# Image and text transformer layer with linear attention and routed experts

A Trainium2 kernel in raw Bass, and a series of changes to it. Each change is traced through the code, then its result is given.

The kernel embeds 2304 image patches in 18 units, adds text and class rows, and runs linear attention and routing over 32 image pairs before the expert products over sorted tiles. Each engine walks its own stream of steps, and named semaphores carry the order between engines. PE multiplies float32r high and low parts: ACT writes the high parts and DVE the low parts (DVE makes both for the position rows), and the patch units pass through a ring of three slots in `xp_hi` and `xp_lo`. The biases of the key and output projections are kept in `bias_bf` as three bfloat16 parts on partitions 0, 64 and 96, and PE adds them by a matmul with `ones_bf` over all 128 partitions. Pool makes these parts from `bias_s` in a chain in which every instruction raises `bias_step` and is waited for before the next one issues.

## The inputs

The reference program's inputs, by name, type and shape:

~~~text
x: float32 [64, 3, 96, 96]
txt: float32 [64, 77, 256]
L0_tok_W: float32 [256, 768]
L0_tok_b: float32 [256]
L0_tok_cls_token: float32 [1, 1, 256]
L0_tok_pos_enc: float32 [1, 37, 256]
L0_attn_Wq: float32 [256, 256]
L0_attn_bq: float32 [256]
L0_attn_Wk: float32 [256, 256]
L0_attn_bk: float32 [256]
L0_attn_Wv: float32 [256, 256]
L0_attn_bv: float32 [256]
L0_attn_Wo: float32 [256, 256]
L0_attn_bo: float32 [256]
L0_ffn_gate_w: float32 [8, 256]
L0_ffn_w_gate: float32 [8, 128, 256]
L0_ffn_w_up: float32 [8, 128, 256]
L0_ffn_w_down: float32 [8, 256, 128]
~~~

## The kernel

This version passes the check below. Parts that the changes do not touch are left out, as marked.

~~~python
from contextlib import ExitStack
import numpy as np
import concourse.bass as bass
from concourse import mybir
F32 = mybir.dt.float32
F32R = mybir.dt.float32r
BF16 = mybir.dt.bfloat16
I32 = mybir.dt.int32
U32 = mybir.dt.uint32
ALU = mybir.AluOpType
ACT = mybir.ActivationFunctionType
AX_X = mybir.AxisListType.X
P = 128
IMAGES = 64
PAIRS = IMAGES // 2
PATCHES = 36
CLS_AT = PATCHES
TXT = 77
TOK = PATCHES + 1 + TXT
TOKENS = IMAGES * TOK
D = 256
KC = D // P
FEAT = 768
FC = FEAT // P
HEADS = 16
DH = D // HEADS
HPC = P // DH
KVW = P + HPC
EXPERTS = 8
INNER = 128
REGION = TOKENS + P
ROW = D + 4
SHIFT, GAIN, ID = D, D + 1, D + 2
QW = 256
PT = IMAGES * PATCHES // P
POS_TILES = 9
SEL_W = P + PATCHES + 1
POS_N, POS_LOW = PATCHES + 3, 64
POS_K = POS_LOW + 48
TILES = (TOKENS + EXPERTS * (P - 1)) // P
NO_TOKEN = 1 << 20
LN_EPS = 1e-5
Z_EPS = 1e-6
CONSTS = {
# ... lines 45 to 47 left out
CONST_W = sum(w for _, w in CONSTS.values())
SLOT_W = TILES * EXPERTS + TILES
ROW_SETS = [range(0, 1), range(1, 2), range(2, 3), range(3, 4), range(4, 6), *(range(n, min(n + 3, 32)) for n in range(6, 32, 3))]
KGW = D + EXPERTS
BIAS_O, BIAS_K, BIAS_W = 0, KGW, 2 * KGW
BIAS_ROWS, BIAS_ONE, BIAS_R = (0, 64, 96), 32, 112
X_RING = 3
class Turn:
    def __init__(self, m, c, unroll=4):
        self.m, self.c, self.unroll, self.fixed = m, c, unroll, isinstance(m, int)
        self.n = unroll * m + c
    def __add__(self, k):
        return Turn(self.m, self.c + k, self.unroll)
    def __sub__(self, k):
        return Turn(self.m, self.c - k, self.unroll)
    def had(self, back):
        return not self.fixed or self.n - back >= 0
    def within(self, count):
        return not self.fixed or 0 <= self.n < count
    def upto(self, back=0, per=1):
        return per * (self.n - back + 1)
    def slot(self, ring):
        return self.c % ring
    def rounds(self, ring, back=0):
        return self.m * (self.unroll // ring) + (self.c - back) // ring + 1
def build(nc, x, txt, w_tok, pos, wq, bq, wkgv, wo, wo_rows, bias, bv, bo_col, wgu, wdown, ids, consts, slots, out):
    scratch = nc.dram_tensor("sorted_rows", (EXPERTS * REGION + P, ROW), F32, kind="Internal").ap()
    with ExitStack() as ctx:
        def sb(name, shape, dt=F32, at=ctx):
            return at.enter_context(nc.sbuf_tensor(name, shape, dt))
        def parts(name, shape, at=ctx):
            return sb(name + "_hi", shape, F32R, at), sb(name + "_lo", shape, F32R, at)
        def ps(name, shape):
            return ctx.enter_context(nc.psum_tensor(name, shape, F32))
        def sem(name):
            return ctx.enter_context(nc.semaphore(name))
# ... lines 84 to 91 left out
        bv_s = sb("bv_s", [P, D])
        bias_bf = sb("bias_bf", [P, BIAS_W], BF16)
        z_eps = sb("z_eps", [P, 1])
        one_neg = sb("one_neg", [P, 1])
# ... lines 96 to 134 left out
        with ExitStack() as room:
            xp_hi, xp_lo = parts("xp", [P, X_RING, FC, P], room)
            posb = sb("posb", [P, POS_TILES, D], at=room)
            pos_s = sb("pos_s", [POS_K, SEL_W + D], at=room)
            pos_r = sb("pos_r", [POS_K, SEL_W + D], F32R, room)
            w_tok_hi, w_tok_lo = parts("w_tok", [P, FC, D], room)
            bias_s = sb("bias_s", [BIAS_R, BIAS_W], at=room)
            bo_s = sb("bo_s", [P, KC, BIAS_R], at=room)
            average = sb("average", [P, P], at=room)
        with ExitStack() as room:
# ... lines 145 to 184 left out
        X_UNIT = FC * P
        sizes = [4 * X_UNIT, FC * D, KC * (KGW + D), KC * D, KC * KGW, KC * D]
        starts = [sum(sizes[:n]) for n in range(len(sizes) + 1)]
        assert starts[-1] <= staging.shape[1]
        x_in, w_tok_raw, wkgv_raw, wq_raw, wo_raw, wo_rows_s = (staging[:, a:b] for a, b in zip(starts, starts[1:]))
        gate_c = wkgv_raw.rearrange("p (k w) -> p k w", k=KC)[:, :, D:KGW]
        wo_gate = wo_raw.rearrange("p (k w) -> p k w", k=KC)[:, :, D:]
        GU, DOWN = KC * 2 * INNER, D
        expert_raw = rows_all[:, 0:TILES // 2, :].rearrange("p t w -> p (t w)")[:, 0:EXPERTS * (GU + DOWN)]
        RAW_PAIRS = -(-EXPERTS * (GU + DOWN) // (2 * ROW))
# ... lines 195 to 200 left out
        b_a, b_y = (b_w[:, 0, :], b_w[:, 1, :]), (b_att[:, 0, :], b_att[:, 1, :])
        gate_mean, wo_gates, bo_gate = b_v[:, 0:EXPERTS], b_v[:, EXPERTS:3 * EXPERTS], b_v[0:BIAS_R, 3 * EXPERTS:4 * EXPERTS]
        def rank_bank(p):
            bank = b_att[:, 0, :] if p < PAIRS - 3 else (b_v, b_t, b_v)[p - PAIRS + 3]
            return bank[0:TOK, KC * KVW:KC * KVW + 2 * EXPERTS]
        region_ends, region_end = b_kg[0:1, 0, 0:EXPERTS], b_kg[0:EXPERTS, 1, 0:1]
        tile_ends = b_att[0:1, 0, 0:2 * EXPERTS]
        def b_tile(banks, t, width, start=0):
            return banks[t.slot(2)][:, start:start + width]
# ... lines 210 to 230 left out
        patches_ready = sem("patches_ready")
        patch_in = [sem(f"patch_in{k}") for k in range(len(ROW_SETS))]
        s_in = [sem(f"s_in{k}") for k in range(2)]
        stats1_done = sem("stats1_done")
# ... lines 235 to 267 left out
        kg_done = sem("kg_done")
        bias_step = sem("bias_step")
        s_bias = sem("s_bias")
        bo_gate_ready = sem("bo_gate_ready")
        gate_part_ready = sem("gate_part_ready")
        logits_ready = sem("logits_ready")
# ... lines 274 to 305 left out
        SMALL_DMAS, WEIGHT_DMAS = 2, 5
        CONST_DMAS = 3
        EXPERT_LOAD = 16
        STEPS_B = range(-5, TILES + 3)
        GU_STEP, DOWN_STEP = 18, 26
        EXPERTS_AT = 18
        def ahead(eng, value):
            return value if isinstance(value, int) else eng.to_reg(value)
        def straight(steps, step):
            for i in steps:
                step(Turn(0, i))
# ... lines 317 to 340 left out
        def pos_bank(n):
            return (b_w[:, 0, :], b_w[:, 1, :], b_t[:, :], b_v[:, :], b_kg[:, 1, :])[n]
        def patch_bank(t):
            bank = (b_att, b_kg)[(t.c // 2) % 2]
            return bank[:, t.c % 2, 0:D]
        block = ctx.enter_context(nc.Block())
        @block.sync
        def _(sp):
            def load_unit(u):
                k = u.slot(4)
                if u.had(4):
                    sp.wait_ge(x_lo_ready, u.upto(4))
                sp.dma_start(x_in[:, k * X_UNIT:(k + 1) * X_UNIT], x[bass.ds(u.n, 1)]).then_inc(x_loaded[k], 16)
            def load_text(n):
                p = Turn(0, n)
                if p.had(2):
                    sp.wait_ge(mv1_ready, p.upto(2))
                sp.dma_start(rows_all[CLS_AT + 1:TOK, 2 * n:2 * n + 2, 0:D],
                             txt[:, 2 * n:2 * n + 2]).then_inc(s_in[p.slot(2)], 16)
# ... lines 360 to 365 left out
            def cls_rows(n):
                half = slice(n * IMAGES // 2, (n + 1) * IMAGES // 2)
                sp.dma_start(rows_all[CLS_AT:CLS_AT + 1, half, 0:D],
                             cls_row[:].rearrange("p (a d) -> p a d", a=1).to_broadcast([1, IMAGES // 2, D])
                             ).then_inc(s_cls_rows, 16)
            W_HALF = FC // 2 * D
# ... lines 372 to 421 left out
            for n in range(6, EXPERTS_AT):
                if n < len(ROW_SETS):
                    patch_rows(n)
                load_text(n)
# ... lines 426 to 459 left out
        def _(pool):
            G = nc.gpsimd
# ... lines 462 to 516 left out
                for b in range(2):
                    G.indirect_dma_start(
                        out=scratch[0:EXPERTS * REGION, :],
                        out_offset=bass.IndirectOffsetOnAxis(ap=place[:, k, b:b + 1], axis=0),
                        in_=rows[:, k, b, :], in_offset=None).then_inc(scattered[k], 16)
            def step(i):
                if 0 <= i - 3:
                    rstd2_of(i - 3)
                if 0 <= i - 4:
                    scatter(i - 4)
                if 0 <= i + 2 < PAIRS:
                    rstd1_of(i + 2)
                if 0 <= i - 3:
                    top_value(i - 3)
                    count_chosen(i - 3)
            done = [0]
            def bias_link(ins):
                ins.then_inc(bias_step, 1)
                done[0] += 1
                pool.wait_ge(bias_step, done[0])
            def bias_parts(columns):
                for r, first in enumerate(BIAS_ROWS):
                    below = slice(first, BIAS_R)
                    whole, part = bias_s[below, columns], bias_bf[below, columns]
                    bias_link(G.tensor_copy(part, whole))
                    if r < 2:
                        rest = slice(BIAS_ROWS[r + 1], BIAS_R)
                        bias_link(G.tensor_tensor(bias_s[rest, columns], bias_s[rest, columns], bias_bf[rest, columns], ALU.subtract))
            bias_link(G.memset(bias_s[:], 0.0))
            bias_link(G.memset(bias_bf[BIAS_ROWS[1]:], 0.0))
            bias_link(G.memset(bias_s[BIAS_ONE:BIAS_ONE + 1, BIAS_K:BIAS_K + D], 1.0))
            pool.wait_ge(s_bias, 16 * len(BIAS_ROWS))
            bias_parts(slice(BIAS_K, BIAS_W))
            bias_parts(slice(0, D))
            pool.wait_ge(bo_gate_ready, 1)
            bias_parts(slice(D, BIAS_K))
            step(-2)
            step(-1)
            pool.wait_ge(s_const, 16 * CONST_DMAS)
            pool.wait_ge(s_posb, 2)
            pool.wait_ge(patches_ready, PT)
            for i in range(PAIRS + 1):
                step(i)
            count_chosen(PAIRS - 2)
            rstd2_of(PAIRS - 2)
            top_value(PAIRS - 2)
            scatter(PAIRS - 3)
            rstd2_of(PAIRS - 1)
            count_chosen(PAIRS - 1)
            top_value(PAIRS - 1)
            scatter(PAIRS - 2)
            scatter(PAIRS - 1)
            def tile_step(j):
                if (j - 1).within(TILES):
                    t = j - 1
                    until, until2 = ahead(pool, 16 * t.rounds(4)), ahead(pool, 16 * t.rounds(4, 4))
                    pool.wait_ge(s_prep, 1)
                    pool.wait_ge(row_loaded[t.slot(4)], until)
                    if t.had(4):
                        pool.wait_ge(stored[t.slot(4)], until2)
# ... lines 577 to 591 left out
        def _(act):
            S = nc.scalar
            def unit(u):
                k = u.slot(4)
                act.wait_ge(x_loaded[k], 16 * u.rounds(4))
                if u.had(X_RING):
                    act.wait_ge(unit_done, u.upto(X_RING))
                S.copy(xp_hi[:, u.slot(X_RING)].rearrange("p f n -> p (f n)"), x_in[:, k * X_UNIT:(k + 1) * X_UNIT]).then_inc(x_hi_ready, 1)
            def turned():
                return b_t[:, 0:4 * TOK].rearrange("p (k t) -> p k t", k=KC)
            def gate_up_high(e):
                act.wait_ge(s_expert_w, 32 * EXPERTS)
                at = e * (GU + DOWN)
                S.copy(wgu_hi[:, e].rearrange("p k d -> p (k d)"), expert_raw[:, at:at + GU]).then_inc(gu_hi_ready, 1)
            def down_high(n):
                for e in (2 * n, 2 * n + 1):
                    at = e * (GU + DOWN) + GU
                    last = S.copy(wdown_hi[:, e], expert_raw[:, at:at + DOWN])
                last.then_inc(down_hi_ready, 2)
            def attention_high(p):
                act.wait_ge(turn_attn_done, p + 1)
                if p >= 1:
                    act.wait_ge(wo_done, p)
                S.copy(attnT_hi[:], turned()).then_inc(attnT_hi_ready, 1)
            def tanh(p):
                act.wait_ge(top_n_ready, p + 1)
                if p >= 2:
                    act.wait_ge(field_step, 5 * (p - 1))
                S.activation(tanh_top[:, p % 2, :], top_n[:, p % 2, :], ACT.Tanh, scale=0.5).then_inc(tanh_ready, 1)
            def normalised(p):
# ... lines 622 to 624 left out
                for b in range(2):
                    last = S.activation(xn[:, b, :], rows_all[0:TOK, 2 * p + b, 0:D], ACT.Identity,
                                        bias=shift1[:, p % 8, b:b + 1], scale=rstd1[:, p % 8, b:b + 1])
                last.then_inc(xn_ready, 1)
            def keys(p):
# ... lines 630 to 633 left out
                if p >= 1:
                    act.wait_ge(k_ready, p)
                S.activation(k_exp[:], b_kg[0:TOK, :, 0:D], ACT.Exp, bias=one_neg[0:TOK, :]).then_inc(kv_parts, 1)
            def denominators(p):
                act.wait_ge(apply_done, p + 1)
                if p >= 1:
                    act.wait_ge(z_done, p)
                heads = b_att[0:TOK, :, 0:KC * KVW].rearrange("p b (k w) -> p b k w", k=KC)
                S.activation(den[:].rearrange("p b (k h) -> p b k h", k=KC), heads[:, :, :, P:KVW], ACT.Identity,
                             bias=z_eps[0:TOK, :]).then_inc(den_done, 1)
            def tokens_high(p):
                act.wait_ge(turn_done, p + 1)
                if p >= 2:
                    act.wait_ge(q_done, p - 1)
                S.copy(xnT_hi[:, p % 2, :, 0:2 * TOK], turned()).then_inc(xnT_hi_ready, 1)
            def queries(p):
# ... lines 650 to 652 left out
                for c in range(KC):
                    at = b_w[:, c, 0:2 * TOK]
                    S.activation(q_exp[:, c, :], at, ACT.Exp, bias=bq_s[:, c:c + 1])
                    last = S.activation(q_relu[:, c, :], at, ACT.Relu, bias=bq_s[:, c:c + 1])
                last.then_inc(q_parts, 1)
            def step(i):
                if 0 <= i - 2:
                    attention_high(i - 2)
                if 0 <= i - 4:
                    tanh(i - 4)
                if 0 <= i + 1 < PAIRS:
                    normalised(i + 1)
                if GU_STEP <= i < GU_STEP + EXPERTS:
                    gate_up_high(i - GU_STEP)
                if DOWN_STEP <= i < DOWN_STEP + EXPERTS // 2:
                    down_high(i - DOWN_STEP)
                if 0 <= i:
                    keys(i)
                if 0 <= i - 1:
                    denominators(i - 1)
                if 0 <= i + 1 < PAIRS:
                    tokens_high(i + 1)
                if 0 <= i:
                    queries(i)
            def w_tok_part(h, arrived):
                half, at = slice(h * FC // 2, (h + 1) * FC // 2), slice(h * FC // 2 * D, (h + 1) * FC // 2 * D)
                act.wait_ge(arrived, 16)
                S.copy(w_tok_hi[:, half].rearrange("p f d -> p (f d)"), w_tok_raw[:, at]).then_inc(w_hi, 1)
            def positions(n):
                act.wait_ge(pos_done, n + 2)
                S.copy(posb[:, 2 * n:2 * n + 2].rearrange("p t d -> p (t d)"), pos_bank(n)).then_inc(posb_ready, 1)
            def positions_last():
                act.wait_ge(pos_done, 1)
                S.copy(posb[:, POS_TILES - 1], pos_bank(4)[:, 0:D]).then_inc(posb_ready, 1)
                S.copy(cls_row[:], pos_bank(4)[0:1, D:2 * D]).then_inc(posb_ready, 1)
            def weight_high(n):
                act.wait_ge(s_weights, 16 * WEIGHT_DMAS)
                act.wait_ge(gate_step, (1, 2, 2)[n])
                raw, hi = ((wkgv_raw, wkgv_hi), (wq_raw, wq_hi), (wo_raw, wo_hi))[n]
                S.copy(hi[:].rearrange("p k d -> p (k d)"), raw).then_inc(weight_hi, 1)
            act.wait_ge(bias_step, 1)
            for row in BIAS_ROWS:
                act.dma_start(bias_s[row:row + 1, :], bias).then_inc(s_bias, 16)
            w_tok_part(0, s_tokw)
            unit(Turn(0, 0))
            w_tok_part(1, s_tokw2)
            unit(Turn(0, 1))
            positions_last()
            positions(0)
            unit(Turn(0, 2))
            positions(1)
            positions(2)
            unit(Turn(0, 3))
            positions(3)
            for n in range(4, PT):
                unit(Turn(0, n))
                if 12 <= n < 15:
                    weight_high(n - 12)
            act.wait_ge(s_small, 16 * SMALL_DMAS)
            step(-1)
            for i in range(PAIRS):
                step(i)
            attention_high(PAIRS - 2)
            tanh(PAIRS - 4)
            denominators(PAIRS - 1)
            tanh(PAIRS - 3)
            attention_high(PAIRS - 1)
            tanh(PAIRS - 2)
            tanh(PAIRS - 1)
            zero_tails(act, range(EXPERTS // 2, EXPERTS))
            S.activation(silu_ahead[:], bq_s[:, 0:1], ACT.Silu)
            def tile_step(j):
# ... lines 725 to 728 left out
                if (j + 2).within(TILES):
                    t = j + 2
                    act.wait_ge(turn_x_done, t.upto())
                    S.copy(xsT_hi[:, t.slot(4)], b_tile(b_x, t, KC * P).rearrange("p (k t) -> p k t", k=KC)).then_inc(xsT_hi_ready, 1)
                if (j - 1).within(TILES):
                    t = j - 1
                    act.wait_ge(turn_a_done, t.upto())
                    if t.had(2):
                        act.wait_ge(down_done, t.upto(2))
                    S.copy(actT_hi[:, t.slot(2)], b_tile(b_a, t, P)).then_inc(actT_hi_ready, 1)
                if (j + 4).within(TILES):
                    t = j + 4
                    until = ahead(act, t.upto())
                    act.wait_ge(s_small, 16)
                    act.wait_ge(affine_ready, until)
                    S.activation(xs[:, t.slot(4)], rows_all[:, bass.ds(t.n, 1), 0:D], ACT.Identity,
                                 bias=affine[:, t.slot(4), 0:1], scale=affine[:, t.slot(4), 1:2]).then_inc(xs_ready, 1)
            straight(STEPS_B, tile_step)
        @block.vector
        def _(dve):
            V = nc.vector
            def low(to, whole, high):
                return V.tensor_tensor(to, whole, high.bitcast(F32), ALU.subtract)
            V.memset(tail_rows[:, 0:ID], 0.0)
            V.memset(tail_rows[:, ID:].bitcast(I32), NO_TOKEN)
            V.memset(half_neg[:], -0.5)
            V.memset(one_neg[:], -1.0)
            V.memset(z_eps[:], Z_EPS)
            V.memset(average[:], 1.0 / D)
            V.memset(ones_bf[:], 1.0).then_inc(s_prep, 1)
            def w_tok_part(h):
                half, at = slice(h * FC // 2, (h + 1) * FC // 2), slice(h * FC // 2 * D, (h + 1) * FC // 2 * D)
                dve.wait_ge(w_hi, h + 1)
                low(w_tok_lo[:, half].rearrange("p f d -> p (f d)"), w_tok_raw[:, at],
                    w_tok_hi[:, half].rearrange("p f d -> p (f d)")).then_inc(w_lo, 1)
            def position():
                for k in range(2):
                    V.memset(xnT_hi[:, k, :, 2 * TOK:].bitcast(F32), 0.0)
                    last = V.memset(xnT_lo[:, k, :, 2 * TOK:].bitcast(F32), 0.0)
                last.then_inc(s_posb, 1)
                dve.wait_ge(s_pos, 16)
                V.tensor_copy(pos_r[:], pos_s[:]).then_inc(pos_split, 1)
                dve.wait_ge(pos_split, 1)
                low(pos_r[POS_LOW:, SEL_W:], pos_s[POS_LOW:, SEL_W:], pos_r[POS_LOW:, SEL_W:]).then_inc(pos_split, 1)
            def tables():
                dve.wait_ge(s_const, 16 * CONST_DMAS)
                V.tensor_copy(earlier[:], con["c_earlier"])
                for k in range(2):
                    last = V.tensor_copy(so_far[:, k], con["c_region"].rearrange("p (b e) -> p b e", b=2))
                last.then_inc(s_posb, 1)
            def patches_out(t):
                dve.wait_ge(unit_done, t.upto())
                if t.n < POS_TILES:
                    dve.wait_ge(posb_ready, t.n // 2 + 3 if t.n < POS_TILES - 1 else 1)
                V.tensor_tensor(patch_out[:, t.n], patch_bank(t), posb[:, t.n % POS_TILES], ALU.add).then_inc(patches_ready, 1)
            def unit(u):
                k = u.slot(4)
                dve.wait_ge(x_hi_ready, u.upto())
                low(xp_lo[:, u.slot(X_RING)].rearrange("p f n -> p (f n)"), x_in[:, k * X_UNIT:(k + 1) * X_UNIT],
                    xp_hi[:, u.slot(X_RING)].rearrange("p f n -> p (f n)")).then_inc(x_lo_ready, 1)
                if u.had(2):
                    patches_out(u - 2)
# ... lines 791 to 798 left out
            def turned():
                return b_t[:, 0:4 * TOK].rearrange("p (k t) -> p k t", k=KC)
            def stats_1(p):
                for k, pairs in enumerate(ROW_SETS):
                    if p == pairs[0]:
                        dve.wait_ge(patch_in[k], 16 * len(row_pieces(pairs)))
                if p == 0:
                    dve.wait_ge(s_cls_rows, 16)
# ... lines 807 to 812 left out
            def tokens_low(p):
                dve.wait_ge(xnT_hi_ready, p + 1)
                low(xnT_lo[:, p % 2, :, 0:2 * TOK], turned(), xnT_hi[:, p % 2, :, 0:2 * TOK]).then_inc(xnT_lo_ready, 1)
            def attention_low(p):
                dve.wait_ge(attnT_hi_ready, p + 1)
                low(attnT_lo[:], turned(), attnT_hi[:]).then_inc(attnT_lo_ready, 1)
# ... lines 819 to 826 left out
            def queries(p):
                dve.wait_ge(q_parts, p + 1)
                if p >= 1:
                    dve.wait_ge(apply_done, p)
                V.scalar_tensor_tensor(qT[:], q_exp[:], 1.0, q_relu[:], ALU.min, ALU.add).then_inc(q_ready, 1)
            def keys(p):
                dve.wait_ge(kv_parts, p + 1)
                if p >= 1:
                    dve.wait_ge(kvm_done, p)
                V.scalar_tensor_tensor(k_sb[:], k_exp[:], 1.0, b_kg[0:TOK, :, 0:D], ALU.min, ALU.max).then_inc(k_ready, 1)
# ... lines 837 to 858 left out
            def stats_2(p):
                dve.wait_ge(h2_ready, p + 1)
                if p >= 4:
                    dve.wait_ge(rstd2_step, 5 * (p - 3))
                stats(lambda b: rows[:, p % 4, b, 0:D], stats2, mv2[:, p % 4], stats2_done, mv2_ready, p)
# ... lines 864 to 908 left out
            def gate_up_low(e):
                at = e * (GU + DOWN)
                dve.wait_ge(gu_hi_ready, e + 1)
                low(wgu_lo[:, e].rearrange("p k d -> p (k d)"), expert_raw[:, at:at + GU],
                    wgu_hi[:, e].rearrange("p k d -> p (k d)")).then_inc(gu_lo_ready, 1)
# ... lines 914 to 919 left out
            def step(i):
                if 0 <= i - 1:
                    masked(i - 1)
                if 0 <= i - 4:
                    places(i - 4)
                if 0 <= i - 2:
                    attention_low(i - 2)
                if 0 <= i - 1:
                    queries(i - 1)
                if 0 <= i + 2 < PAIRS:
                    stats_1(i + 2)
                if GU_STEP < i <= GU_STEP + EXPERTS:
                    gate_up_low(i - GU_STEP - 1)
                if DOWN_STEP < i <= DOWN_STEP + EXPERTS // 2:
                    down_low(i - DOWN_STEP - 1)
                if 0 <= i - 3:
                    route(i - 3)
                if 0 <= i:
                    keys(i)
                    values(i)
                if 0 <= i - 2:
                    residual(i - 2)
                    gate_logits(i - 2)
                if 0 <= i - 1:
                    attention(i - 1)
                if 0 <= i + 1 < PAIRS:
                    tokens_low(i + 1)
                if 0 <= i - 2:
                    stats_2(i - 2)
            def gate_centred():
                dve.wait_ge(gate_pe, 1)
                V.tensor_tensor(gate_c, gate_c, gate_mean.rearrange("p (k e) -> p k e", k=1).to_broadcast([P, KC, EXPERTS]),
                                ALU.subtract).then_inc(gate_step, 1)
            def gate_columns():
                dve.wait_ge(gate_pe, 2)
                dve.wait_ge(s_bias, 16 * len(BIAS_ROWS))
                V.tensor_copy(wo_gate, wo_gates.rearrange("p (k e) -> p k e", k=KC)).then_inc(gate_step, 1)
                V.tensor_copy(bias_s[:, BIAS_O + D:BIAS_K], bo_gate).then_inc(bo_gate_ready, 1)
            def weight_low(n):
                whole, high, to = ((wkgv_raw, wkgv_hi, wkgv_lo), (wq_raw, wq_hi, wq_lo), (wo_raw, wo_hi, wo_lo))[n]
                dve.wait_ge(weight_hi, n + 1)
                low(to[:].rearrange("p k d -> p (k d)"), whole, high[:].rearrange("p k d -> p (k d)")).then_inc(weight_step, 1)
            def room_setup():
                for n in (PT - 2, PT - 1):
                    patches_out(Turn(0, n))
                dve.wait_ge(patches_ready, PT)
                V.memset(v_sb[:, :, :, P:], 1.0)
                V.memset(rows[:, :, :, ID + 1:], 0.0).then_inc(room_ready, 1)
            units(dve, unit, [
                position, lambda: w_tok_part(0), 0, lambda: w_tok_part(1), 1, 2, 3, 4, 5, tables, *range(6, 10),
                gate_centred, 10, 11, gate_columns, 12, lambda: weight_low(0), 13, lambda: weight_low(1), lambda: step(-2), 14,
                lambda: weight_low(2), 15, 16, 17, lambda: step(-1), room_setup])
            for i in range(PAIRS):
                step(i)
            masked(PAIRS - 1)
            places(PAIRS - 4)
            attention_low(PAIRS - 2)
            queries(PAIRS - 1)
            route(PAIRS - 3)
            attention(PAIRS - 1)
            residual(PAIRS - 2)
            gate_logits(PAIRS - 2)
            route(PAIRS - 2)
            stats_2(PAIRS - 2)
            attention_low(PAIRS - 1)
            places(PAIRS - 3)
# ... lines 986 to 992 left out
            def link(ins):
                ins.then_inc(table_step, 1)
                done[0] += 1
                dve.wait_ge(table_step, done[0])
            dve.wait_ge(table_pe, 1)
            V.tensor_copy(tail_at[:], region_ends).then_inc(table_ready, 1)
            link(V.tensor_scalar(held[:], region_end, con["c_regcol"][:, 0:1], float(P - 1), ALU.subtract, ALU.add))
            link(V.tensor_copy(held_i[:], held[:]))
            link(V.tensor_scalar(tiles_i[:], held_i[:], P.bit_length() - 1, None, ALU.logical_shift_right))
# ... lines 1002 to 1004 left out
            def over_slots(ap):
                return ap.rearrange("p (a e) -> p a e", a=1).to_broadcast([1, TILES, EXPERTS])
# ... lines 1007 to 1025 left out
                        xsT_hi[:, t.slot(4)]).then_inc(xsT_lo_ready, 1)
                if (j - 1).within(TILES):
                    t = j - 1
                    dve.wait_ge(actT_hi_ready, t.upto())
                    low(actT_lo[:, t.slot(2)], b_tile(b_a, t, P), actT_hi[:, t.slot(2)]).then_inc(actT_lo_ready, 1)
                if (j - 2).within(TILES):
                    t = j - 2
                    dve.wait_ge(down_done, t.upto())
                    if t.had(4):
                        dve.wait_ge(stored[t.slot(4)], 16 * t.rounds(4, 4))
                    V.tensor_tensor(result[:, t.slot(4)], b_tile(b_y, t, D), rows_all[:, bass.ds(t.n, 1), 0:D],
                                    ALU.add).then_inc(result_ready, 1)
                if (j + 5).within(TILES):
                    t = j + 5
                    until = ahead(dve, 16 * t.rounds(4))
                    dve.wait_ge(s_posb, 2)
                    dve.wait_ge(row_loaded[t.slot(4)], until)
                    V.tensor_copy(affine[:, t.slot(4), :], rows_all[:, bass.ds(t.n, 1), SHIFT:GAIN + 1]).then_inc(affine_ready, 1)
            straight(STEPS_B, tile_step)
        @block.tensor
        def _(pe):
            T = nc.tensor
            def product(to, left, right, start, stop):
                (left_hi, left_lo), (right_hi, right_lo) = left, right
                T.matmul(to, left_hi, right_hi, start=start, stop=False)
                T.matmul(to, left_hi, right_lo, start=False, stop=False)
                return T.matmul(to, left_lo, right_hi, start=False, stop=stop)
            def unit(u):
                xk = u.slot(X_RING)
                if u.had(4):
                    pe.wait_ge(patches_ready, u.upto(4))
                pe.wait_ge(x_lo_ready, u.upto())
                for f in range(FC):
                    if u.fixed and u.n == 0 and f % (FC // 2) == 0:
                        pe.wait_ge(w_lo, f // (FC // 2) + 1)
                    last = product(patch_bank(u), (xp_hi[:, xk, f, :], xp_lo[:, xk, f, :]),
                                   (w_tok_hi[:, f, :], w_tok_lo[:, f, :]), f == 0, f == FC - 1)
                last.then_inc(unit_done, 1)
            def rank(p):
                pe.wait_ge(chosen_ready, p + 1)
                if p >= 1:
                    pe.wait_ge(so_far_ready, p)
                if p < PAIRS - 3:
                    pe.wait_ge(attn_ready, p + 3)
                elif p == PAIRS - 3:
                    pe.wait_ge(v_ready, PAIRS)
                elif p == PAIRS - 2:
                    pe.wait_ge(attnT_lo_ready, PAIRS)
                else:
                    pe.wait_ge(place_ready, PAIRS - 2)
                ranks = rank_bank(p)
                T.matmul(ranks, earlier[:], chosen[:, p % 2].rearrange("p b e -> p (b e)"), start=True, stop=False)
                T.matmul(ranks[:, EXPERTS:], ones_bf[0:TOK, :], chosen[:, p % 2, 0, :], start=False, stop=False)
                for b in range(2):
                    last = T.matmul(ranks, ones_bf[:, :], so_far[:, p % 2, b:b + 1, :].to_broadcast([P, 2, EXPERTS]),
                                    start=False, stop=(b == 1))
                last.then_inc(rank_done, 1)
# ... lines 1083 to 1104 left out
            def project(p):
                k_, tokens = p % 2, [slice(b * TOK, (b + 1) * TOK) for b in range(2)]
                pe.wait_ge(xnT_lo_ready, p + 1)
                if p >= 1:
                    pe.wait_ge(k_ready, p)
                    pe.wait_ge(gate_part_ready, p)
                for b in range(2):
                    to = b_kg[0:TOK, b, 0:KGW]
                    T.matmul(to, ones_bf[:], bias_bf[:, BIAS_K:], start=True, stop=False)
                    for k in range(KC):
                        last = product(to, (xnT_hi[:, k_, k, tokens[b]], xnT_lo[:, k_, k, tokens[b]]),
# ... lines 1116 to 1125 left out
            def project_out(p):
# ... lines 1127 to 1130 left out
                for b in range(2):
                    to = b_w[0:TOK, b, 0:KGW]
                    T.matmul(to, ones_bf[:], bias_bf[:, BIAS_O:BIAS_K], start=True, stop=False)
                    for c in range(KC):
                        at = slice(b * TOK, (b + 1) * TOK)
                        last = product(to, (attnT_hi[:, c, at], attnT_lo[:, c, at]), (wo_hi[:, c, :], wo_lo[:, c, :]),
                                       False, c == KC - 1)
# ... lines 1138 to 1159 left out
            def queries(p):
# ... lines 1161 to 1164 left out
                for c in range(KC):
                    for k in range(KC):
                        w = slice(c * P, (c + 1) * P)
                        last = product(b_w[:, c, 0:QW], (wq_hi[:, k, w], wq_lo[:, k, w]),
                                       (xnT_hi[:, p % 2, k, :], xnT_lo[:, p % 2, k, :]), k == 0, k == KC - 1)
                last.then_inc(q_done, 1)
            def step(i):
                if 0 <= i - 4:
                    rank(i - 4)
                if 0 <= i - 1:
                    key_value(i - 1)
                if 0 <= i - 2:
                    turn_attention(i - 2)
                if 0 <= i:
                    project(i)
                if 0 <= i - 2:
                    project_out(i - 2)
                if 0 <= i - 1:
                    apply(i - 1)
                if 0 <= i + 1 < PAIRS:
                    turn_tokens(i + 1)
                if 0 <= i:
                    queries(i)
# ... lines 1188 to 1194 left out
            def gate_weights():
                pe.wait_ge(gate_step, 1)
                for c in range(KC):
                    for k in range(KC):
                        at = k * D + c * P
                        T.matmul(wo_gates[:, c * EXPERTS:(c + 1) * EXPERTS], wo_rows_s[:, at:at + P], gate_c[:, k, :],
                                 start=(k == 0), stop=(k == KC - 1))
                for k in range(KC):
                    last = T.matmul(bo_gate, bo_s[:, k, :], gate_c[:, k, :], start=(k == 0), stop=(k == KC - 1))
                last.then_inc(gate_pe, 1)
            def early_step(n):
                pe.wait_ge(s_const, 16 * CONST_DMAS)
                pe.wait_ge(s_posb, 1)
                step(n)
            def position(t, bank, at):
                start = t * P % PATCHES
                return T.matmul(bank[:, at:at + D], pos_r[:, start:start + P], pos_r[:, SEL_W:], start=True, stop=True)
            def positions():
                pe.wait_ge(pos_split, 2)
                position(POS_TILES - 1, pos_bank(4), 0)
                T.matmul(pos_bank(4)[0:1, D:2 * D], pos_r[:, SEL_W - 1:SEL_W], pos_r[:, SEL_W:],
                         start=True, stop=True).then_inc(pos_done, 1)
                for n in range(4):
                    position(2 * n, pos_bank(n), 0)
                    position(2 * n + 1, pos_bank(n), D).then_inc(pos_done, 1)
            positions()
            units(pe, unit, [0, 1, 2, lambda: pe.wait_ge(posb_ready, 2), *range(3, 9), gate_centre, 9, 10, gate_weights,
                             *range(11, 17), lambda: early_step(-1), 17])
            pe.wait_ge(s_posb, 2)
            pe.wait_ge(weight_step, 3)
            pe.wait_ge(bias_step, 18)
            pe.wait_ge(patches_ready, PT)
            for i in range(PAIRS):
                step(i)
            rank(PAIRS - 4)
            key_value(PAIRS - 1)
            turn_attention(PAIRS - 2)
            apply(PAIRS - 1)
            project_out(PAIRS - 2)
            rank(PAIRS - 3)
            turn_attention(PAIRS - 1)
            project_out(PAIRS - 1)
            rank(PAIRS - 2)
            rank(PAIRS - 1)
            pe.wait_ge(so_far_ready, PAIRS)
            for b in range(2):
                T.matmul(region_ends, ones_bf[:, 0:1], so_far[:, PAIRS % 2, b, :], start=(b == 0), stop=(b == 1))
            for b in range(2):
                last = T.matmul(region_end, so_far[:, PAIRS % 2, b, :], ones_bf[:, 0:1], start=(b == 0), stop=(b == 1))
            last.then_inc(table_pe, 1)
            pe.wait_ge(table_step, 4)
            T.matmul(tile_ends, tiles_f[:], con["c_tri"], start=True, stop=True).then_inc(table_pe, 1)
            pe.wait_ge(table_ready, 3)
            pe.wait_ge(gu_lo_ready, EXPERTS)
            pe.wait_ge(down_lo_ready, EXPERTS)
            expert_of = [[pe.alloc_register(f"expert{g}_{k}") for k in range(EXPERT_LOAD)] for g in range(2)]
            def load_experts(g):
                pe.reg_load(expert_of[g % 2], slot_expert[0:1, g * EXPERT_LOAD:(g + 1) * EXPERT_LOAD])
            load_experts(0)
            load_experts(1)
            def expert(t):
                return pe.snap(expert_of[t.n // EXPERT_LOAD % 2][t.slot(EXPERT_LOAD)], min_val=0, max_val=EXPERTS - 1)
# ... lines 1257 to 1287 left out
def constants():
# ... lines 1289 to 1291 left out
    e = np.arange(EXPERTS)
    region = np.zeros((P, 2 * EXPERTS), f)
    region[TOK, 0:EXPERTS] = e * REGION
    tables = {
        "c_ident": np.eye(P, dtype=f),
        "c_earlier": np.triu(np.ones((TOK, TOK), f), 1),
        "c_mask": np.concatenate([np.repeat(own, DH, axis=1), own], axis=1),
        "c_weight8": np.tile((EXPERTS - e).astype(f), (TOK, 1)),
        "c_region": region,
        "c_regcol": (e * REGION).astype(f)[:, None],
        "c_tri": np.concatenate([np.triu(np.ones((EXPERTS, EXPERTS), f)), np.eye(EXPERTS, dtype=f)], axis=1),
    }
    packed, at = np.zeros((P, CONST_W), f), 0
    for name, (height, width) in CONSTS.items():
        packed[0:height, at:at + width] = tables[name]
        at += width
    return packed
def slot_constants():
    t = np.arange(TILES)
    return np.concatenate([np.repeat(t, EXPERTS), t * P]).astype(np.float32)[None]
def selectors():
    s = np.zeros((POS_N, SEL_W), np.float32)
    c = np.arange(SEL_W - 1)
    s[c % PATCHES, c] = 1.0
    s[PATCHES, c] = 1.0
    s[PATCHES + 1:, SEL_W - 1] = 1.0
    return s
def stacked(a):
    s = np.zeros((POS_K, a.shape[1]), np.float32)
    s[0:POS_N], s[POS_LOW:POS_LOW + POS_N] = a, a
    return s
def biases(bo, bk):
    s = zeros(1, BIAS_W)
    s[0, BIAS_O:BIAS_O + D], s[0, BIAS_K:BIAS_K + D] = bo, bk
    return s
def bias_columns(bo):
    s = zeros(P, KC, BIAS_R)
    for row in BIAS_ROWS:
        s[:, :, row] = bo.reshape(KC, P).T
    return s
def zeros(*shape):
    return np.zeros(shape, np.float32)
def token_ids():
    at = np.concatenate([np.arange(1, PATCHES + 1), [0], np.arange(PATCHES + 1, TOK)])
    return (np.arange(IMAGES)[None, :] * TOK + at[:, None]).astype(np.int32)
def kernel(**inputs):
    import numpy as _np
    import concourse.bacc as _bacc
    from concourse import mybir as _mybir
    from concourse.bass_utils import run_bass_kernel_spmd as _run
    v = {k.replace("L0_", ""): _np.asarray(a) for k, a in inputs.items()}
    def chunks(a):
        return a.reshape(-1, P, a.shape[-1]).transpose(1, 0, 2)
    px = 16
    patches = v["x"].reshape(IMAGES, 3, 6, px, 6, px).transpose(0, 2, 4, 1, 3, 5).reshape(PT, P, FC, P)
    layout = {
        "x": patches.transpose(0, 3, 2, 1).reshape(PT, P, -1),
        "txt": v["txt"].transpose(1, 0, 2),
        "w_tok": chunks(v["tok_W"].T).reshape(P, -1),
        "pos": stacked(_np.concatenate([selectors(), _np.concatenate([
            v["tok_pos_enc"][0, 1:], v["tok_b"][None], v["tok_cls_token"].reshape(1, D), v["tok_pos_enc"][0, 0:1]])], axis=1)),
        "wq": chunks(v["attn_Wq"].T).reshape(P, -1),
        "bq": v["attn_bq"].reshape(KC, P).T,
        "wkgv": chunks(_np.concatenate([v["attn_Wk"].T, v["ffn_gate_w"].T, v["attn_Wv"].T], axis=1)).reshape(P, -1),
        "wo": chunks(_np.concatenate([v["attn_Wo"].T, zeros(D, EXPERTS)], axis=1)).reshape(P, -1),
        "wo_rows": chunks(v["attn_Wo"]).reshape(P, -1),
        "bias": biases(v["attn_bo"], v["attn_bk"]),
        "bv": _np.tile(v["attn_bv"][None], (P, 1)),
        "bo_col": bias_columns(v["attn_bo"]),
# ... lines 1361 to 1369 left out
    for name, a in layout.items():
        a = _np.ascontiguousarray(a)
        arrays[f"in_{name}"] = a
        args[name] = nc.dram_tensor(f"in_{name}", a.shape, _mybir.dt.from_np(a.dtype), kind="ExternalInput").ap()
    out = nc.dram_tensor("out_0", (TOKENS, D), _mybir.dt.float32, kind="ExternalOutput").ap()
# ... lines 1375 to 1378 left out
~~~

## The check

Each version is built for the chip and then run in the instruction-level simulator with its race detector on. The run must end, and the outputs must be finite and agree with the reference within bounds. A version can fail by a data race (a PSUM bank conflict among them), a semaphore race, a deadlock, NaN or inf, wrong values, a read of memory that it has not written, or a refusal by the build. The simulator fills memory that was never written with NaN and refuses most reads of bytes that still belong to an earlier tile.

## Change 1, to the kernel above

~~~diff
--- before.py
+++ after.py
@@ -690,9 +690,6 @@
                 act.wait_ge(gate_step, (1, 2, 2)[n])
                 raw, hi = ((wkgv_raw, wkgv_hi), (wq_raw, wq_hi), (wo_raw, wo_hi))[n]
                 S.copy(hi[:].rearrange("p k d -> p (k d)"), raw).then_inc(weight_hi, 1)
-            act.wait_ge(bias_step, 1)
-            for row in BIAS_ROWS:
-                act.dma_start(bias_s[row:row + 1, :], bias).then_inc(s_bias, 16)
             w_tok_part(0, s_tokw)
             unit(Turn(0, 0))
             w_tok_part(1, s_tokw2)
@@ -754,6 +751,7 @@
             V.memset(half_neg[:], -0.5)
             V.memset(one_neg[:], -1.0)
             V.memset(z_eps[:], Z_EPS)
+            V.memset(bias_bf[BIAS_ROWS[2]:], 0.0)
             V.memset(average[:], 1.0 / D)
             V.memset(ones_bf[:], 1.0).then_inc(s_prep, 1)
             def w_tok_part(h):
@@ -952,9 +950,23 @@
                                 ALU.subtract).then_inc(gate_step, 1)
             def gate_columns():
                 dve.wait_ge(gate_pe, 2)
-                dve.wait_ge(s_bias, 16 * len(BIAS_ROWS))
                 V.tensor_copy(wo_gate, wo_gates.rearrange("p (k e) -> p k e", k=KC)).then_inc(gate_step, 1)
-                V.tensor_copy(bias_s[:, BIAS_O + D:BIAS_K], bo_gate).then_inc(bo_gate_ready, 1)
+                V.tensor_copy(bias_s[:, BIAS_O + D:BIAS_K], bo_gate).then_inc(bias_step, 1)
+                dve.wait_ge(bias_step, 1)
+                V.tensor_copy(bias_bf[0:BIAS_R], bias_s[:]).then_inc(bias_step, 1)
+                second, third = slice(BIAS_ROWS[1], BIAS_ROWS[2]), slice(BIAS_ROWS[2], BIAS_R)
+                dve.wait_ge(bias_step, 2)
+                for rows_of in (second, third):
+                    last = V.tensor_tensor(bias_s[rows_of], bias_s[rows_of], bias_bf[rows_of], ALU.subtract)
+                last.then_inc(bias_step, 1)
+                dve.wait_ge(bias_step, 3)
+                for rows_of in (second, third):
+                    last = V.tensor_copy(bias_bf[rows_of], bias_s[rows_of])
+                last.then_inc(bias_step, 1)
+                dve.wait_ge(bias_step, 4)
+                V.tensor_tensor(bias_s[third], bias_s[third], bias_bf[third], ALU.subtract).then_inc(bias_step, 1)
+                dve.wait_ge(bias_step, 5)
+                V.tensor_copy(bias_bf[third], bias_s[third]).then_inc(bias_step, 1)
             def weight_low(n):
                 whole, high, to = ((wkgv_raw, wkgv_hi, wkgv_lo), (wq_raw, wq_hi, wq_lo), (wo_raw, wo_hi, wo_lo))[n]
                 dve.wait_ge(weight_hi, n + 1)
@@ -1051,7 +1063,7 @@
                 T.matmul(to, left_hi, right_lo, start=False, stop=False)
                 return T.matmul(to, left_lo, right_hi, start=False, stop=stop)
             def unit(u):
-                xk = u.slot(X_RING)
+                xk = u.slot(2)
                 if u.had(4):
                     pe.wait_ge(patches_ready, u.upto(4))
                 pe.wait_ge(x_lo_ready, u.upto())
~~~

The change adds a splitting of the bias into bfloat16 parts to DVE's `gate_columns` while Pool's chain stays, removes ACT's loads of `bias_s`, and makes PE's `unit` index its operands with `u.slot(2)`. Two things are to be checked: whether Pool's wait for 48 on `s_bias` still has instructions that reach it, and whether PE reads each unit from the slot of `xp_hi` and `xp_lo` that ACT and DVE filled.

The loop removed from ACT, `act.dma_start(bias_s[row:row + 1, :], bias).then_inc(s_bias, 16)` over three rows, supplied 3 × 16 = 48. Pool keeps `pool.wait_ge(s_bias, 16 * len(BIAS_ROWS))`, so that wait has lost its whole count and Pool stops there. ACT and DVE fill `u.slot(X_RING)`, slot 2 for unit 2, while PE's `xk = u.slot(2)` gives slot 0. Both are faults, but the first shows only after the third memset of Pool's bias chain, and the second needs the loads of three units.

An earlier pair lies in the engines' opening instructions. After five other memsets DVE issues `V.memset(bias_bf[BIAS_ROWS[2]:], 0.0)`, which writes partitions 96 to 127 and raises no semaphore. The second link of Pool's bias chain, `G.memset(bias_bf[BIAS_ROWS[1]:], 0.0)`, writes partitions 64 to 127 over the same 528 columns. The wait in front of it is `bias_step` at 1, raised by Pool's own memset of `bias_s`.

The two writes of partitions 96 to 127 are therefore unordered, which is a data race. Both store zeros, so either order of this pair alone leaves the same bytes.

Verdict: it fails with a data race.

Result: the version failed with a data race.

~~~text
RaceCondition: Single-core race (core 0)
WRITE(bias_bf) without proper synchronization with prior op WRITE(bias_bf) which is DVE instruction #6, but this WRITE is only synchronized with DVE instructions through #0.
Prior Instruction I-4260 : DVE Memset out=[dt.uint32@bias_bf_set+25344:[[264, 32], [1, 264]]] mode=Const constant=0 
Current Instruction I-499 :  PL Memset wait:S[bias_step]>=1 out=[dt.bfloat16@bias_bf_set+33792:[[528, 64], [1, 528]]] mode=Const constant=0  update:S[bias_step]++1
~~~

## Change 2, to the kernel above

~~~diff
--- before.py
+++ after.py
@@ -1222,7 +1222,7 @@
                              *range(11, 17), lambda: early_step(-1), 17])
             pe.wait_ge(s_posb, 2)
             pe.wait_ge(weight_step, 3)
-            pe.wait_ge(bias_step, 18)
+            pe.wait_ge(bias_step, 17)
             pe.wait_ge(patches_ready, PT)
             for i in range(PAIRS):
                 step(i)
~~~

The change lowers the count of `bias_step` for which PE waits before its main loop from 18 to 17. Two things are to be checked: whether Pool's last copy into `bias_bf` is ordered before the matmuls of `project_out` that read its columns, and whether 17 increments cover every write of the columns that `project` reads.

Pool's links are 3 memsets and 3 × 5 operations of `bias_parts`, 18 in all. Number 18 copies into partitions 96 to 111 of `bias_bf`, columns 256 to 263, which `project_out` reads through `bias_bf[:, BIAS_O:BIAS_K]`. Its link makes Pool wait for 18 before `step(-2)`, which calls `rstd1_of(0)`. ACT's `step(-1)` reads `rstd1` in `normalised(0)`, a read that the passing kernel must order after that call by a wait in the lines left out, and then issues `tokens_high(0)`; the Trainium skill's page "TensorE: Matmul & The Clock Gate" states that ACT's queue is strict FIFO. DVE's `tokens_low(0)` waits for `xnT_hi_ready` at 1 and raises `xnT_lo_ready`, for which `project(0)` waits in PE's step 0. `project_out(0)` follows in step 2, so copy 18 is complete before it.

`project` reads `bias_bf[:, BIAS_K:]`, columns 264 to 527. Their writes are the memset, number 2, and the copies of the first `bias_parts`, numbers 4, 6 and 8. Columns 0 to 255 end with number 13. Each link waits for its own count before the next issues, so 17 covers all of these.

Verdict: it passes the check.

Result: the version passed the check.

## Change 3, to the kernel above

~~~diff
--- before.py
+++ after.py
@@ -542,10 +542,8 @@
                     if r < 2:
                         rest = slice(BIAS_ROWS[r + 1], BIAS_R)
                         bias_link(G.tensor_tensor(bias_s[rest, columns], bias_s[rest, columns], bias_bf[rest, columns], ALU.subtract))
-            bias_link(G.memset(bias_s[:], 0.0))
-            bias_link(G.memset(bias_bf[BIAS_ROWS[1]:], 0.0))
-            bias_link(G.memset(bias_s[BIAS_ONE:BIAS_ONE + 1, BIAS_K:BIAS_K + D], 1.0))
-            pool.wait_ge(s_bias, 16 * len(BIAS_ROWS))
+            pool.wait_ge(s_bias, 16)
+            bias_link(G.memset(bias_bf[BIAS_ROWS[2]:], 0.0))
             bias_parts(slice(BIAS_K, BIAS_W))
             bias_parts(slice(0, D))
             pool.wait_ge(bo_gate_ready, 1)
@@ -690,9 +688,7 @@
                 act.wait_ge(gate_step, (1, 2, 2)[n])
                 raw, hi = ((wkgv_raw, wkgv_hi), (wq_raw, wq_hi), (wo_raw, wo_hi))[n]
                 S.copy(hi[:].rearrange("p k d -> p (k d)"), raw).then_inc(weight_hi, 1)
-            act.wait_ge(bias_step, 1)
-            for row in BIAS_ROWS:
-                act.dma_start(bias_s[row:row + 1, :], bias).then_inc(s_bias, 16)
+            act.dma_start(bias_s[:], bias).then_inc(s_bias, 16)
             w_tok_part(0, s_tokw)
             unit(Turn(0, 0))
             w_tok_part(1, s_tokw2)
@@ -952,7 +948,7 @@
                                 ALU.subtract).then_inc(gate_step, 1)
             def gate_columns():
                 dve.wait_ge(gate_pe, 2)
-                dve.wait_ge(s_bias, 16 * len(BIAS_ROWS))
+                dve.wait_ge(s_bias, 16)
                 V.tensor_copy(wo_gate, wo_gates.rearrange("p (k e) -> p k e", k=KC)).then_inc(gate_step, 1)
                 V.tensor_copy(bias_s[:, BIAS_O + D:BIAS_K], bo_gate).then_inc(bo_gate_ready, 1)
             def weight_low(n):
@@ -1222,7 +1218,7 @@
                              *range(11, 17), lambda: early_step(-1), 17])
             pe.wait_ge(s_posb, 2)
             pe.wait_ge(weight_step, 3)
-            pe.wait_ge(bias_step, 18)
+            pe.wait_ge(bias_step, 16)
             pe.wait_ge(patches_ready, PT)
             for i in range(PAIRS):
                 step(i)
@@ -1321,8 +1317,10 @@
     s[0:POS_N], s[POS_LOW:POS_LOW + POS_N] = a, a
     return s
 def biases(bo, bk):
-    s = zeros(1, BIAS_W)
-    s[0, BIAS_O:BIAS_O + D], s[0, BIAS_K:BIAS_K + D] = bo, bk
+    s = zeros(BIAS_R, BIAS_W)
+    for row in BIAS_ROWS:
+        s[row, BIAS_O:BIAS_O + D], s[row, BIAS_K:BIAS_K + D] = bo, bk
+    s[1, BIAS_K:BIAS_K + D] = 1.0
     return s
 def bias_columns(bo):
     s = zeros(P, KC, BIAS_R)
~~~

The change builds all rows of `bias_s` on the host, loads them with one DMA, and replaces Pool's three opening memsets with one of `bias_bf` from partition 96. Two things are to be checked: whether every partition of `bias_bf` that the matmuls with `ones_bf` read is written and sums to the same bias, and whether the new counts of `s_bias` and `bias_step` cover all the writes they guard.

The one memset, `G.memset(bias_bf[BIAS_ROWS[2]:], 0.0)`, writes partitions 96 to 127. Each `bias_parts` begins with a copy into partitions 0 to 111, and its three calls take columns 264 to 527, 0 to 255 and 256 to 263. All 128 partitions of all 528 columns are thus written, with 112 to 127 left at zero. The host now puts `bo` and `bk` on rows 0, 64 and 96, zeros elsewhere, and 1.0 on row 1 over the `bk` columns. Row 1 lies outside the subtractions, which start at 64, and 1.0 is exact in bfloat16, so the sum over partitions is the same as with row 32.

One DMA fills `bias_s[:]`, 112 by 528, and raises `s_bias` by 16; the Trainium skill's page "DMA: Bandwidth & Descriptors" has the full 16 mean that all data landed. Pool and DVE both wait for 16 before touching `bias_s`. `bias_step` gets 1 + 3 × 5 = 16 increments, each waited for before the next link, so PE's wait for 16 covers the last copy.

Verdict: it passes the check.

Result: the version passed the check.
